# A change to a kernel

A Trainium2 kernel in raw Bass. Each change is traced through the code before it is run; then its result is given, and at the end why.

## The inputs

The reference program's inputs, by name, type and shape:

~~~text
x: float32 [4096, 128]
adj: float32 [4096, 4096]
L0_gnn_h0: float32 [4096, 128]
L0_gnn_a: float32 [256, 1]
L0_gnn_temp: float32 [5]
L1_gnn_weight: float32 [128, 128]
L1_gnn_bias: float32 [128]
L2_gnn_gcn_w: float32 [128, 128]
L2_gnn_gcn_b: float32 [128]
L2_gnn_ln_g: float32 [128]
L2_gnn_ln_b: float32 [128]
L2_gnn_w_in: float32 [128, 512]
L2_gnn_conv_w: float32 [256, 4]
L2_gnn_conv_b: float32 [256]
L2_gnn_w_xp: float32 [256, 40]
L2_gnn_w_dt: float32 [8, 256]
L2_gnn_b_dt: float32 [256]
L2_gnn_A_log: float32 [256, 16]
L2_gnn_D_skip: float32 [256]
L2_gnn_w_out: float32 [256, 128]
L3_gnn_W: float32 [128, 128]
L3_gnn_B: float32 [128]
~~~

## The kernel

This version passes the check below. Parts that the changes do not touch are left out, as marked.

~~~python
from contextlib import ExitStack
import concourse.bass as bass
from concourse import mybir
ALU = mybir.AluOpType
ACT = mybir.ActivationFunctionType
AX_X = mybir.AxisListType.X
F32, BF16, F16 = mybir.dt.float32, mybir.dt.bfloat16, mybir.dt.float16
F8, U8, I32 = mybir.dt.float8e4, mybir.dt.uint8, mybir.dt.int32
RMAX = bass.bass_isa.ReduceOp.max
P = 128
N = 4096
D = 128
NT = N // P
BANK = 512
COLS = D + 3
ALPHA = 0.2
THRESH = 1e-6
EPS = 1e-5
SUMSCALE = 16384.0
HALFMAX = 30000.0
ROWNORM = 11.32
SPREAD = 14.0
DI = 256
NH = DI // P
DS = 16
DTR = 8
KC = 4
T = 1024
NCH = N // T
TB = T // BANK
TPC = T // P
class Chain:
    def __init__(self, eng, sem):
        self.eng, self.sem, self.start, self.per = eng, sem, 0, None
    def begin(self, idx=0, per=None):
        self.idx, self.k = idx, 0
        self.per = self.per if per is None else per
    def __call__(self, ins):
        self.k += 1
        ins.then_inc(self.sem, 1)
        at = self.start + self.k
        if self.per is not None:
            at = at + self.idx * self.per
        self.eng.wait_ge(self.sem, at)
    def end(self):
        if self.per is None:
            self.per = self.k
        assert self.per == self.k
    def close(self, n=1):
        self.start += n * self.per
        self.per = None
def build(nc, A, out):
    ctx = ExitStack()
    with ctx:
        ctx.enter_context(nc.allow_non_contiguous_dma(reason="a few small vectors go to one element a partition"))
        sb = lambda n, s, d: ctx.enter_context(nc.sbuf_tensor(n, s, d))
        sem = lambda n: ctx.enter_context(nc.semaphore(n))
        xs = sb("xs", [P, NT, D], F32)
        feat = sb("feat", [P, NT, D], F32)
        y1 = sb("y1", [P, NT, 2 * COLS], F16)
        y2 = sb("y2", [P, NT, 2 * COLS], F16)
# ... lines 62 to 66 left out
        s1T = sb("s1T", [P, 2, N], F8)
        s2T = sb("s2T", [P, 2, N], F8)
# ... lines 69 to 74 left out
        coe = sb("coe", [P, 5], F32)
# ... lines 76 to 96 left out
        EE = sb("EE", [P, 2, NT], F32)
# ... lines 98 to 103 left out
        dsc = sb("dsc", [P, NT], F32)
        rden = sb("rden", [P, NT], F32)
        rsum = sb("rsum", [P, NT], F32)
        k2 = sb("k2", [P, NT], F32)
        g1 = sb("g1", [P, NT], F32)
        g2 = sb("g2", [P, NT], F32)
        sc = sb("sc", [P, 48], F32)
        stat = sb("stat", [P, 4], F32)
        red = sb("red", [P, 4], F32)
        ta = sb("ta", [P, 2, 2 * COLS], F32)
        tb = sb("tb", [P, 2 * COLS], F32)
        tc = sb("tc", [P, COLS + 9], F32)
        h0t = sb("h0t", [P, 2, D], F32)
# ... lines 117 to 124 left out
        xn = sb("xn", [P, 2, D], F32)
# ... lines 126 to 129 left out
        PS = ctx.enter_context(nc.psum_tensor("PS", [P, 8, BANK], F32))
        stS = nc.dram_tensor("scratch_s1T", [NT, P, N], U8).ap()
        stM = nc.dram_tensor("scratch_mT", [NT, P, N], U8).ap()
        f2d = nc.dram_tensor("scratch_f2", [1, N], F32).ap()
        bcd = nc.dram_tensor("scratch_bc", [2 * DS, N], F32).ap()
# ... lines 135 to 139 left out
        S = {n: sem(n) for n in (
# ... lines 141 to 150 left out
        def passed(eng):
            eng.sem_inc(S["pad"], 1)
        def rows(ap):
            return ap.rearrange("p a n -> p (a n)").bitcast(F32)[:, 0:4 * T].rearrange("p (k t) -> p k t", t=T)
# ... lines 155 to 163 left out
        BC = adjt[:, :, :].rearrange("p a n -> p (a n)").rearrange("p (s k t) -> p s k t", k=2, t=T)
        NB = 4
# ... lines 166 to 169 left out
        PER = NH * DS
        CR = {"m_h": 2, "m_dBu": NH * NB, "m_hC": NH * NB, "m_st": 4, "m_y": 2, "m_yg": 2 * NH, "m_o": 2, "m_yo": 2, "m_x3": 2,
              "m_bcS": 16, "m_out": 32}
        PE_AHEAD = {4: range(16), 8: [16], 9: [17], 10: [18], 11: [19], 14: [20], 15: [21], 18: [22], 19: [23]}
        ACT_AHEAD = {7: [0, 1], 12: [2, 3], 17: [4], **{20 + k // 2: [5 + k - 1, 5 + k] for k in range(1, 10, 2)}}
        DVE_AHEAD = {27 + k: [k] for k in range(4)}
        SYNC_AHEAD = 12
        EARLY = 4
        assert min(*PE_AHEAD, *ACT_AHEAD, *DVE_AHEAD) >= EARLY
        def halves(ap, a):
            if isinstance(a, int):
                return ap[:, NH * (a % 2):NH * (a % 2) + NH, :]
            return ap[:, bass.ds((a & 1) * NH, NH), :]
        def half(ap, a, h):
            if isinstance(a, int):
                return ap[:, NH * (a % 2) + h, :]
            return ap[:, bass.ds((a & 1) * NH + h, 1), :].rearrange("p o t -> p (o t)")
        def chunks(eng, ahead, parts, steps, tail, c0):
            for k in range(parts):
                ahead(k, c0, 0)
            steps(c0, 0, 0, EARLY, True)
            def chunk(c, a, more):
                steps(c, a, EARLY, PER, more)
                tail(c, a, more, lambda: steps(c + 1, a + 1, 0, EARLY, True) if more else None)
            with eng.Fori(0, NCH - 1) as a:
                chunk(a + c0 if c0 else a, a, True)
            chunk(c0 + NCH - 1, NCH - 1, False)
        def bank2(b):
            return PS[:, b:b + TB, :].rearrange("p b n -> p (b n)")
        def mamba_sync(q, c0):
            def ahead(k, c, a):
                q.wait_ge(S["m_dbcE"], c + 1)
                passed(q)
                q.dma_start(bcd[:, bass.ds(a * T, T)], dbcs[DTR:DTR + 2 * DS, :]).then_inc(S["m_bcS"], 16)
            def steps(c, a, lo, hi, more):
                if lo == 0:
                    q.wait_ge(S["m_bcS"], c * 16 + (CR["m_bcS"] + 16))
                for n in range(NB if lo else 0, DS if lo else NB):
                    q.wait_ge(S["m_dBu"], c * PER + NH * (n + 1))
                    q.wait_ge(S["m_hC"], c * PER + NH * (n + 1))
                    passed(q)
                    q.dma_start(BC[:, n % NB, :, :], bcd.rearrange("(k n) t -> n k t", k=2)[n, :, bass.ds(a * T, T)].partition_broadcast(P)).then_inc(S[f"m_BC{n % NB}"], 16)
                    if more and n == SYNC_AHEAD:
                        ahead(0, c + 1, a + 1)
            def tail(c, a, more, early):
                early()
                if not c0:
                    q.wait_ge(S["m_x3"], c + (CR["m_x3"] + 1))
                    passed(q)
                    q.dma_start(out.rearrange("(t p) d -> p t d", p=P)[:, bass.ds(a * TPC, TPC), :], zo).then_inc(S["m_out"], 16)
            chunks(q, ahead, 1, steps, tail, c0)
# ... lines 221 to 252 left out
            def steps(c, a, lo, hi, more):
                for i in range(lo, hi):
                    if more:
                        for k in PE_AHEAD.get(i, ()):
                            ahead(k, c + 1, a + 1)
                    h = i % NH
                    if i == 0:
                        p.wait_ge(S["m_yg"], c * NH + CR["m_yg"])
                    p.wait_ge(S["m_hC"], c * PER + (CR["m_hC"] + i + 1))
                    for b in range(TB):
                        ins = p.matmul(PS[:, TB * h + b, :], idf[:], hC[:, i % 2, b * BANK:(b + 1) * BANK], start=(i < NH), stop=(i >= PER - NH))
                    ins.then_inc(S["m_y"], 1)
            def tail(c, a, more, early):
                p.wait_ge(S["m_sp"], c * NH + (2 * NH if more else NH))
                p.wait_ge(S["m_yg"], c * NH + (CR["m_yg"] + NH))
                for t in range(TPC):
                    for h in range(NH):
                        ins = p.matmul(PS[:, 6 + t // 4, t % 4 * D:t % 4 * D + D], yg[:, h, t * P:(t + 1) * P], wout[:, h, :], start=(h == 0), stop=(h == NH - 1))
                ins.then_inc(S["m_yo"], 1)
                early()
            chunks(p, ahead, 24, steps, tail, c0)
        def mamba_scalar(s, ch, c0):
            def ahead(k, c, a):
# ... lines 276 to 291 left out
                else:
                    h, j = (k - 5) // 5, (k - 5) % 5
                    v_, w = bank2(4 + TB * h), half(dtu4, a, h)
                    if j == 0:
                        if h == 0:
                            ch.begin(a, 4 * NH)
                            s.wait_ge(S["m_x3"], c + (CR["m_x3"] - 1))
                            if not c0:
                                s.wait_ge(S["m_out"], c * 16 + (CR["m_out"] - 16))
                        s.wait_ge(S["m_dt"], c * NH + h + 1)
                        ch(s.activation(ex[:, h, :], v_, ACT.Abs, bias=bdt[:, h:h + 1]))
# ... lines 303 to 310 left out
                    else:
                        if h == 0:
                            s.wait_ge(S["m_dt"], c * NH + NH)
                            s.wait_ge(S["m_bcS"], c * 16 + (CR["m_bcS"] + 16))
                        passed(s)
                        s.activation(lnw[:, h, :], w, ACT.Ln).then_inc(S["m_sp"], 1)
                        if h == NH - 1:
                            ch.end()
            def steps(c, a, lo, hi, more):
                for i in range(lo, hi):
                    n, h = i // NH, i % NH
                    if i == 0:
                        s.wait_ge(S["m_dtu"], c + 1)
                    s.wait_ge(S["m_h"], c * PER + (i + 1))
                    passed(s)
                    s.activation(dA[:, i % 2, :], half(dt4, a, h), ACT.Exp, scale=Aneg[:, h, n:n + 1]).then_inc(S["m_dA"], 1)
                    if more:
                        for k in ACT_AHEAD.get(i, ()):
                            ahead(k, c + 1, a + 1)
            def tail(c, a, more, early):
                early()
                for r in range(1 if c0 else 2):
                    s.wait_ge(S["m_var"], (c - c0 if c0 else c) * (1 if c0 else 2) + (2 * NCH if c0 else 0) + r + 1)
                    s.activation(rstd8[:], mv8[:, :, 1], ACT.Sqrt, bias=sc[:, 12:13]).then_inc(S["m_std"], 1)
            chunks(s, ahead, 15, steps, tail, c0)
            ch.close(NCH)
        def mamba_gpsimd(g, c0):
            def steps(c, a, lo, hi, more):
                g.wait_ge(S["m_dtu"], c + 1)
                for i in range(lo, hi):
                    n, h = i // NH, i % NH
                    if h == 0:
                        g.wait_ge(S[f"m_BC{n % NB}"], c * (16 * DS // NB) + 16 * (n // NB + 1))
                    g.wait_ge(S["m_h"], c * PER + (i + 1))
                    passed(g)
                    g.tensor_tensor(dBu[:, i % 2, :], half(dtu4, a, h), BC[:, n % NB, 0, :], ALU.mult).then_inc(S["m_dBu"], 1)
            chunks(g, None, 0, steps, lambda c, a, more, early: early(), c0)
        def mamba_vector(v, ct, c0):
# ... lines 349 to 362 left out
            def steps(c, a, lo, hi, more):
                def readout(i):
                    n, h = i // NH, i % NH
                    v.wait_ge(S["m_h"], c * PER + (CR["m_h"] + i + 1))
                    v.tensor_copy(state[:, i:i + 1], hh[:, i % 4, T - 1:T]).then_inc(S["m_st"], 1)
                    if h == 0:
                        v.wait_ge(S[f"m_BC{n % NB}"], c * (16 * DS // NB) + 16 * (n // NB + 1))
                    v.wait_ge(S["m_y"], c * PER + (i + 1))
                    v.tensor_tensor(hC[:, i % 2, :], hh[:, i % 4, :], BC[:, n % NB, 1, :], ALU.mult).then_inc(S["m_hC"], 1)
                for i in range(lo, hi):
                    v.wait_ge(S["m_dA"], c * PER + i + 1)
                    v.wait_ge(S["m_dBu"], c * PER + (CR["m_dBu"] + i + 1))
                    v.wait_ge(S["m_st"], c * PER + (i + 1))
                    v.wait_ge(S["m_hC"], c * PER + (CR["m_hC"] + i - 3))
                    v.tensor_tensor_scan(hh[:, i % 4, :], dA[:, i % 2, :], dBu[:, i % 2, :], state[:, i:i + 1], ALU.mult, ALU.add).then_inc(S["m_h"], 1)
                    if more:
# ... lines 379 to 383 left out
            def tail(c, a, more, early):
                ct.begin(a, 1 + NH + 3 * (1 if c0 else 2))
                v.wait_ge(S["m_y"], c * PER + (CR["m_y"] + PER))
                for h in range(NH):
                    u_ = half(u4, a, h)
# ... lines 389 to 391 left out
                r = xs[:, bass.ds(a * TPC, TPC), :]
                v.wait_ge(S["m_yo"], c + (CR["m_yo"] + 1))
                ct(v.tensor_tensor(zt, PS[:, 6:8, :].rearrange("p b (t d) -> p (b t) d", d=D), r, ALU.add))
                v.sem_inc(S["m_o"], 1)
                for k in range(1 if c0 else 2):
# ... lines 397 to 402 left out
                    ins.then_inc(S["m_var"], 1)
                    v.wait_ge(S["m_std"], (c - c0 if c0 else c) * (1 if c0 else 2) + (2 * NCH if c0 else 0) + k + 1)
                    ct(v.reciprocal(rstd8[:], rstd8[:]))
                    for t in range(TPC):
# ... lines 407 to 417 left out
        GT = s1r[:, :, :].rearrange("p a n -> p (a n)").bitcast(F32)
        KEYS1, KEYS2, CONV, GCN, DIST = range(5)
        ASKS = [2, 2, 1, 1, 3]
        RHS = [xs, feat, feat, feat, feat]
        STEPS = [17, 14, 7, 6, 9]
        NEG = -9000000000000000.0
        def if_general(eng, body):
            eng.wait_ge(S["s_flag"], 1)
            r = eng.value_load(flag[0:1, 0:1])
            with eng.If(r > 0):
                eng.drain().then_inc(S["g_bar"], 1)
                eng.wait_ge(S["g_bar"], 5)
                body(eng)
        def general_sync(q):
            q.dma_start(xs[:, :, :], A["x"].rearrange("(t p) d -> p t d", p=P)).then_inc(S["g_in"], 16)
            q.dma_start(f2row[:, 0:N], f2d[0].partition_broadcast(P)).then_inc(S["g_in"], 16)
            q.dma_start(W3[:], A["L3_gnn_W"]).then_inc(S["g_in"], 16)
            q.dma_start(b3row[:], A["L3_gnn_B"].partition_broadcast(P)).then_inc(S["g_in"], 16)
            for m in range(5):
                if m == DIST:
                    mamba_sync(q, NCH)
                with q.Fori(0, NT) as it:
                    q.wait_ge(S["g_end"], it + (1 + m * NT))
                    passed(q)
                    if m == KEYS2:
                        q.dma_start(h0t[:, 0, :], h0_rows[bass.ds(it, 1)].rearrange("o p d -> (o p) d")).then_inc(S["g_adj"], 16)
                    q.dma_start(A0, adj_rows[bass.ds(it, 1)].rearrange("o p n -> (o p) n")).then_inc(S["g_adj"], 16)
                    if m == DIST:
                        q.wait_ge(S["g_fin"], it + 2)
                        passed(q)
                        q.dma_start(out_rows[bass.ds(it, 1)].rearrange("o p d -> (o p) d"), outt[:, 0, :]).then_inc(S["g_out"], 16)
            q.wait_ge(S["g_out"], 16 * NT)
        def general_pe(p):
            def product(m):
                with p.Fori(0, NT) as it:
                    p.wait_ge(S["g_rows"], it + (1 + m * NT))
                    for g in range(8):
                        if g >= 2:
                            p.wait_ge(S["g_trE"], it * 8 + (8 * m * NT + g - 1))
                        for k in range(4):
                            j = 4 * g + k
                            src = A0 if m in (CONV, GCN) else A1
                            ins = p.transpose(PS[:, 4 + g % 2, k * P:(k + 1) * P], src[:, j * P:(j + 1) * P], idf[:])
# ... lines 461 to 465 left out
                    if m == GCN:
                        p.wait_ge(S["g_hx"], it + 1)
                        p.transpose(PS[:, 6, 0:P], xn[:, 0, :], idf[:]).then_inc(S["g_hT"], 1)
            def project(k, W):
                with p.Fori(0, NT) as t:
                    p.wait_ge(S["g_px"], t + (1 + k * NT))
                    p.transpose(PS[:, 4, 0:P], xn[:, 0, :], idf[:]).then_inc(S["g_pT"], 1)
                    p.wait_ge(S["g_pE"], t + (1 + k * NT))
                    p.matmul(PS[:, 5, 0:D], xTt[:, 0, :], W[:], start=True, stop=True).then_inc(S["g_py"], 1)
# ... lines 475 to 484 left out
        def general_scalar(s, ch):
# ... lines 486 to 488 left out
                    def asked():
                        asks[0] += 1
                        s.wait_ge(S["g_ask"], it * ASKS[m] + asks[0])
# ... lines 492 to 511 left out
            def project(k):
                with s.Fori(0, NT) as t:
                    s.wait_ge(S["g_pT"], t + (1 + k * NT))
                    s.activation(xTt[:, 0, :], PS[:, 4, 0:P], ACT.Copy).then_inc(S["g_pE"], 1)
            product(KEYS1)
            product(KEYS2)
            s.wait_ge(S["g_fin"], 1)
            s.activation(dsc[:], dinv[:], ACT.Sqrt).then_inc(S["g_std"], 1)
            project(0)
            product(CONV)
# ... lines 522 to 526 left out
        def general_gpsimd(g):
            mamba_gpsimd(g, NCH)
        def general_vector(v, ct, norm):
            row = lambda ap, t: ap[:, bass.ds(t, 1), :].rearrange("p o d -> p (o d)")
            z = tb[:, 0:D]
# ... lines 532 to 537 left out
                    def ask(ins):
                        asks[0] += 1
                        ins.then_inc(S["g_ask"], 1)
                        v.wait_ge(S["g_did"], it * ASKS[m] + (base + asks[0]))
# ... lines 542 to 654 left out
        block = ctx.enter_context(nc.Block())
        def tiles(eng, step, n=NT, lag=0):
            head = 4 if lag else 2
            for it in range(head):
                step(it, it % 2, it)
            with eng.Fori(head // 2, n // 2) as i:
                step(i * 2, 0, None)
                step(i * 2 + 1, 1, None)
            for it in range(n, n + lag):
                step(it, it % 2, it)
        @block.sync
        def _(q):
            q.dma_start(xs[:, :, :], A["x"].rearrange("(t p) d -> p t d", p=P)).then_inc(S["s_x"], 16)
            q.dma_start(acol[:], A["L0_gnn_a"].rearrange("(k d) o -> d (k o)", k=2)).then_inc(S["s_x"], 16)
            q.dma_start(adjt[:, 0, :], adj_rows[0]).then_inc(S["adj0"], 16)
# ... lines 670 to 692 left out
            def step(it, par, static):
                q.wait_ge(S["a_s1E"], 4 * (it + 1))
                passed(q)
                q.dma_start(stS[bass.ds(it, 1)].rearrange("o p n -> (o p) n"), s1T[:, par, :].bitcast(U8)).then_inc(S[f"a_stS{par}"], 16)
                q.dma_start(stM[bass.ds(it, 1)].rearrange("o p n -> (o p) n"), mT[:, par, :].bitcast(U8)).then_inc(S[f"a_stM{par}"], 16)
                if static is None or static < NT - 2:
                    q.wait_ge(S["a_s1"], it + 1)
                    passed(q)
                    q.dma_start(adjt[:, par, :], adj_rows[bass.ds(it + 2, 1)].rearrange("o p n -> (o p) n")).then_inc(S[f"adj{par}"], 16)
# ... lines 702 to 711 left out
            def step(it, par, static):
                if static == 0:
                    q.wait_ge(S["a_prod"], NT)
                    q.wait_ge(S["a_s2"], NT)
                elif static == 1:
                    pass
                else:
                    q.wait_ge(S["b_prod"], it - 1)
                passed(q)
                q.dma_start(s1T[:, par, :].bitcast(U8), stS[bass.ds(it, 1)].rearrange("o p n -> (o p) n")).then_inc(S[f"b_ldS{par}"], 16)
                q.dma_start(mT[:, par, :].bitcast(U8), stM[bass.ds(it, 1)].rearrange("o p n -> (o p) n")).then_inc(S[f"b_ldM{par}"], 16)
                if static is None or static >= 2:
                    q.wait_ge(S["b_x1"], it - 1)
                passed(q)
                q.dma_start(h0t[:, par, :], h0_rows[bass.ds(it, 1)].rearrange("o p d -> (o p) d")).then_inc(S[f"b_h{par}"], 16)
            tiles(q, step)
            for st, prev in (("c", "b"), ("d", "c")):
                def step(it, par, static):
                    if static == 0:
                        q.wait_ge(S[prev + "_prod"], NT)
                    elif static != 1:
                        q.wait_ge(S[st + "_prod"], it - 1)
                    passed(q)
                    q.dma_start(mT[:, par, :].bitcast(U8), stM[bass.ds(it, 1)].rearrange("o p n -> (o p) n")).then_inc(S[f"{st}_ldM{par}"], 16)
                tiles(q, step)
            mamba_sync(q, 0)
            q.wait_ge(S["m_out"], CR["m_out"] + 16 * NCH)
            q.wait_ge(S["s_f2d"], 16)
            if_general(q, general_sync)
        @block.tensor
        def _(p):
            p.wait_ge(S["s_id"], 4)
            p.wait_ge(S["s_x"], 32)
            for t in range(NT):
                g = t // 4
                if t % 4 == 0 and g >= 2:
                    p.wait_ge(S["s_xT"], g - 1)
                ins = p.transpose(PS[:, g % 2, (t % 4) * P:(t % 4 + 1) * P], xs[:, t, :], idf[:])
                if t % 4 == 3:
                    ins.then_inc(S["s_tr0"], 1)
            p.wait_ge(S["s_xT"], NT // 4)
            p.wait_ge(S["s_col"], 1)
            for b in range(8):
                ins = p.matmul(PS[:, b, :], a2rep[:], xT[:, b * BANK:(b + 1) * BANK], start=True, stop=True)
                ins.then_inc(S["s_f"], 1)
            p.wait_ge(S["s_fc"], 8)
            for t in range(NT):
                ins = p.matmul(PS[:, 0, 2 * t:2 * t + 2], xT[:, t * P:(t + 1) * P], acol[:], start=True, stop=True)
            ins.then_inc(S["s_f"], 1)
            p.wait_ge(S["p_w"], 1)
            p.matmul(PS[:, 1, 0:2 * D], ones[:], tb[:, 0:2 * D], start=True, stop=True).then_inc(S["s_f"], 1)
            p.wait_ge(S["s_y0"], 1)
            def step(it, par, static):
                if static is None or static < NT:
                    p.wait_ge(S[f"adj{par}"], 16 * (it // 2 + 1) if static is not None else 16 * (it - par) // 2 + 16)
                    for g in range(8):
                        if static != 0 or g >= 2:
                            p.wait_ge(S["a_adjE"], 8 * it + g - 1)
                        for k in range(4):
                            j = 4 * g + k
                            ins = p.transpose(PS[:, 4 + g % 2, k * P:(k + 1) * P], adjt[:, par, j * P:(j + 1) * P], idf[:])
                        ins.then_inc(S["a_adjT"], 1)
                    p.wait_ge(S["a_s1"], it + 1)
                    for g in range(4):
                        if static != 0 or g >= 2:
                            p.wait_ge(S["a_s1E"], 4 * it + g - 1)
                        bank = PS[:, 6 + g % 2, :].bitcast(BF16)
                        for k in range(8):
                            j = 8 * g + k
                            ins = p.transpose(bank[:, k * P:(k + 1) * P], s1r[:, par, j * P:(j + 1) * P], idb[:])
                        ins.then_inc(S["a_s1Tp"], 1)
                if static is None or static >= 1:
                    op = 1 - par
                    p.wait_ge(S["a_s1E"], 4 * it)
                    if static is None or static >= 3:
                        p.wait_ge(S["a_tail"], it - 2)
                    passed(p)
                    for j in range(NT):
                        p.matmul(PS[:, 2 * op, 0:2 * COLS], s1T[:, op, j * P:(j + 1) * P], y1[:, j, :], start=(j == 0), stop=(j == NT - 1))
                    p.wait_ge(S["a_s2"], it)
                    passed(p)
                    for j in range(NT):
                        ins = p.matmul(PS[:, 2 * op + 1, 0:2 * COLS], s2T[:, op, j * P:(j + 1) * P], y2[:, j, :], start=(j == 0), stop=(j == NT - 1))
                    ins.then_inc(S["a_prod"], 1)
            tiles(p, step, lag=1)
            def step(it, par, static):
                if static == 0:
                    p.wait_ge(S["a_spl"], NT)
                    p.wait_ge(S["a_low"], NT)
                if static is None or static < NT:
                    p.wait_ge(S[f"b_ldS{par}"], (it - par) * 8 + 16)
                    if static is None or static >= 2:
                        p.wait_ge(S["b_tail"], it - 1)
                    passed(p)
                    for j in range(NT):
                        p.matmul(PS[:, 2 * par, 0:2 * D], s1T[:, par, j * P:(j + 1) * P], y1b[:, j, :], start=(j == 0), stop=(j == NT - 1))
                    p.wait_ge(S["b_s2"], it + 1)
                    passed(p)
                    for j in range(NT):
                        ins = p.matmul(PS[:, 2 * par + 1, 0:2 * D], s2T[:, par, j * P:(j + 1) * P], y2b[:, j, :], start=(j == 0), stop=(j == NT - 1))
                    ins.then_inc(S["b_prod"], 1)
                if static is None or static >= 2:
                    project("b", W1, it - 2, par)
            def project(st, W, t, par):
                p.wait_ge(S[st + "_x1" if st == "b" else st + "_x"], t + 1)
                if st == "d" and t is not None:
                    p.wait_ge(S["d_xTe"], t)
                p.transpose(PS[:, 4, 0:P], xn[:, par, :], idf[:]).then_inc(S[st + "_xTp"], 1)
                if W is not None:
                    p.wait_ge(S[st + "_xTe"], t + 1)
                    p.wait_ge(S[st + "_low"], t)
                    p.matmul(PS[:, 5, 0:D], xTt[:, par, :], W[:], start=True, stop=True).then_inc(S[st + "_y"], 1)
            tiles(p, step, lag=2)
            for st, W, y, prev in (("c", Wg, y1, "b"), ("d", None, y2, "c")):
                def step(it, par, static):
                    if static == 0:
                        p.wait_ge(S[prev + "_hi"], NT)
                        p.wait_ge(S[prev + "_low"], NT)
                    if static is None or static < NT:
                        p.wait_ge(S[f"{st}_ldM{par}"], (it - par) * 8 + 16)
                        if static is None or static >= 2:
                            p.wait_ge(S[st + "_x"], it - 1)
                        passed(p)
                        for j in range(NT):
                            ins = p.matmul(PS[:, par, 0:2 * D], mT[:, par, j * P:(j + 1) * P], y[:, j, 0:2 * D], start=(j == 0), stop=(j == NT - 1))
                        ins.then_inc(S[st + "_prod"], 1)
                    if static is None or static >= 2:
                        project(st, W, it - 2, par)
# ... lines 840 to 844 left out
        def _(g):
# ... lines 846 to 852 left out
            def step(it, par, static):
                g.wait_ge(S["a_s1E"], 4 * it + 4)
                if static is None or static >= 2:
                    g.wait_ge(S["a_prod"], it - 1)
                passed(g)
                g.tensor_tensor(s2T[:, par, :], mT[:, par, :], s1T[:, par, :], ALU.subtract, saturate=False).then_inc(S["a_s2"], 1)
            tiles(g, step)
            g.wait_ge(S["s_red"], 3)
            g.partition_all_reduce(stat[:], red[:], P, RMAX).then_inc(S["s_red"], 1)
            for st, x in (("b", "b_x1"), ("c", "c_x")):
                def step(it, par, static):
                    g.wait_ge(S[x], it + 1)
                    g.tensor_copy(xs[:, bass.ds(it, 1), :].rearrange("p o d -> p (o d)"), xn[:, par, :]).then_inc(S[st + "_cp"], 1)
                tiles(g, step)
            mamba_gpsimd(g, 0)
            if_general(g, general_gpsimd)
        @block.scalar
        def _(s):
# ... lines 871 to 895 left out
            def step(it, par, static):
                if static is None or static < NT:
                    for g in range(8):
                        s.wait_ge(S["a_adjT"], 8 * it + g + 1)
                        if g == 0 and (static is None or static >= 2):
                            s.wait_ge(S[f"a_stM{par}"], (it - par) * 8)
                            s.wait_ge(S["a_s2"], it - 1)
                        passed(s)
                        s.activation(mT[:, par, g * BANK:(g + 1) * BANK], PS[:, 4 + g % 2, :], ACT.Copy, saturate=False).then_inc(S["a_adjE"], 1)
                    for g in range(4):
                        s.wait_ge(S["a_s1Tp"], 4 * it + g + 1)
                        if g == 0 and (static is None or static >= 2):
                            s.wait_ge(S[f"a_stS{par}"], (it - par) * 8)
                            s.wait_ge(S["a_prod"], it - 1)
                        passed(s)
                        s.activation(s1T[:, par, g * 1024:(g + 1) * 1024], PS[:, 6 + g % 2, :].bitcast(BF16), ACT.Copy, saturate=False).then_inc(S["a_s1E"], 1)
                if static is None or static >= 2:
                    t = it - 2
                    s.wait_ge(S["a_prod"], it - 1)
                    if static is None or static >= 4:
                        s.wait_ge(S["a_tail"], it - 3)
                    s.activation(ta[:, par, :], PS[:, 2 * par, 0:2 * COLS], ACT.Copy, scale=Ea[:, bass.ds(t, 1)]).then_inc(S["a_ta"], 1)
                    s.wait_ge(S["a_feat"], it - 1)
                    f = feat[:, bass.ds(t, 1), :].rearrange("p o d -> p (o d)")
                    s.activation(y1b[:, bass.ds(t, 1), 0:D].rearrange("p o d -> p (o d)"), f, ACT.Copy, scale=Es2[:, 0, bass.ds(t, 1)])
                    s.activation(y2b[:, bass.ds(t, 1), 0:D].rearrange("p o d -> p (o d)"), f, ACT.Copy, scale=Es2[:, 1, bass.ds(t, 1)]).then_inc(S["a_spl"], 1)
            tiles(s, step, lag=2)
            s.wait_ge(S["s_ex"], 2)
            s.activation(dsc[:], dinv[:], ACT.Sqrt).then_inc(S["s_exd"], 1)
            def rstd_step(st, t, par):
                s.wait_ge(S[st + "_var"], t + 1)
                s.activation(rstd[:, par:par + 1], mv[:, 1:2], ACT.Sqrt, bias=sc[:, 12:13]).then_inc(S[st + "_std"], 1)
            def evac_xT(st, t, par, scale):
                s.wait_ge(S[st + "_xTp"], t + 1)
                s.activation(xTt[:, par, :], PS[:, 4, 0:P], ACT.Copy).then_inc(S[st + "_xTe"], 1)
                s.wait_ge(S[st + "_y"], t + 1)
            def step(it, par, static):
                if static is None or static < NT:
                    s.wait_ge(S["b_prod"], it + 1)
                    if static is None or static >= 2:
                        s.wait_ge(S["b_tail"], it - 1)
                    s.activation(ta[:, par, 0:2 * D], PS[:, 2 * par, 0:2 * D], ACT.Copy, scale=g1[:, bass.ds(it, 1)]).then_inc(S["b_ta"], 1)
                    rstd_step("b", it, par)
                if static is None or static >= 2:
                    t, op = it - 2, par
                    evac_xT("b", t, op, None)
                    s.activation(y1[:, bass.ds(t, 1), 0:D].rearrange("p o d -> p (o d)"), PS[:, 5, 0:D], ACT.Copy, scale=dsc[:, bass.ds(t, 1)]).then_inc(S["b_hi"], 1)
            tiles(s, step, lag=2)
            def step(it, par, static):
                if static is None or static < NT:
                    s.wait_ge(S["c_prod"], it + 1)
                    if static is None or static >= 2:
                        s.wait_ge(S["c_x"], it - 1)
                    s.activation(ta[:, par, 0:D], PS[:, par, D:2 * D], ACT.Copy).then_inc(S["c_ta"], 1)
                    rstd_step("c", it, par)
                if static is None or static >= 2:
                    t, op = it - 2, par
                    evac_xT("c", t, op, None)
                    s.activation(y2[:, bass.ds(t, 1), 0:D].rearrange("p o d -> p (o d)"), PS[:, 5, 0:D], ACT.Copy, scale=sc[:, 11:12]).then_inc(S["c_hi"], 1)
            tiles(s, step, lag=2)
            def step(it, par, static):
                if static is None or static < NT:
                    s.wait_ge(S["d_prod"], it + 1)
                    if static is None or static >= 2:
                        s.wait_ge(S["d_x"], it - 1)
                    s.activation(ta[:, par, 0:D], PS[:, par, D:2 * D], ACT.Copy, scale=sc[:, 13:14]).then_inc(S["d_ta"], 1)
                    rstd_step("d", it, par)
                if static is None or static >= 2:
                    t = it - 2
                    s.wait_ge(S["d_xTp"], t + 1)
                    s.activation(h2T[:, bass.ds(t * P + 3, P)], PS[:, 4, 0:P], ACT.Identity, scale=lng[:, 0:1], bias=lnb[:, 0:1]).then_inc(S["d_xTe"], 1)
# ... lines 967 to 970 left out
        def _(v):
# ... lines 972 to 1030 left out
            ct = Chain(v, S["g_chain"])
            def row(ap, t):
                return ap[:, bass.ds(t, 1), :].rearrange("p o d -> p (o d)")
            def step(it, par, static):
                if static is None or static < NT:
                    ch.begin(it)
                    v.wait_ge(S[f"adj{par}"], (it - par) * 8 + 16)
                    if static is None or static >= 2:
                        v.wait_ge(S["a_s1Tp"], 4 * (it - 1))
                    ch(v.scalar_tensor_tensor(out=s1r[:, par, :], in0=adjt[:, par, :], scalar=0.0, in1=adjt[:, par, :],
                                              op0=ALU.is_gt, op1=ALU.not_equal, accum_out=cnt[:, bass.ds(it, 1)]))
                    v.scalar_tensor_tensor(out=s1r[:, par, :], in0=f2row[:, 0:N], scalar=nf1[:, bass.ds(it, 1)], in1=adjt[:, par, :],
                                           op0=ALU.is_gt, op1=ALU.mult).then_inc(S["a_s1"], 1)
                    ch.end()
                if static is None or static >= 2:
                    t = it - 2
                    one = lambda ap: ap[:, bass.ds(t, 1)]
                    ct.begin(t)
                    Bq = PS[:, 2 * par + 1, 0:2 * COLS]
                    v.wait_ge(S["a_ta"], it - 1)
                    taq = ta[:, par, :]
                    sq = slice(D + 1, D + 2 + COLS, COLS)
                    ct(v.scalar_tensor_tensor(out=tb[:], in0=Bq, scalar=one(Eb), in1=taq, op0=ALU.mult, op1=ALU.add))
                    ct(v.tensor_scalar(tc[:, 0:2], taq[:, sq], one(Ea), None, ALU.mult))
                    ct(v.scalar_tensor_tensor(out=tc[:, 2:4], in0=Bq[:, sq], scalar=one(Eb2), in1=tc[:, 0:2], op0=ALU.mult, op1=ALU.add))
                    ct(v.tensor_copy(tc[:, 6:7], Bq[:, D + 2:D + 3]))
                    ct(v.tensor_tensor(one(deg), PS[:, 2 * par, D + 2:D + 3], tc[:, 6:7], ALU.add))
                    ct(v.tensor_tensor(tc[:, 4:5], tc[:, 2:3], tc[:, 3:4], ALU.add))
                    v.sem_inc(S["a_tail"], 1)
                    ct(v.tensor_tensor(tc[:, 8:8 + D + 1], tb[:, 0:D + 1], tb[:, COLS:COLS + D + 1], ALU.add))
                    ct(v.reciprocal(one(rden), tc[:, 8 + D:9 + D]))
                    ct(v.tensor_scalar(tc[:, 5:6], tc[:, 4:5], one(rden), 0.5 * SUMSCALE, ALU.mult, ALU.mult))
                    ct(v.tensor_scalar(one(rsum), tc[:, 5:6], one(rden), None, ALU.mult))
                    ct(v.tensor_tensor(tc[:, 4:5], sc[:, 22:23], one(rsum), ALU.subtract))
                    ct(v.tensor_tensor(tc[:, 5:6], sc[:, 4:5], one(rden), ALU.mult))
                    ct(v.tensor_scalar(tb[:, 0:D], row(xs, t), tc[:, 4:5], None, ALU.mult))
                    ct(v.scalar_tensor_tensor(out=tb[:, 0:D], in0=tc[:, 8:8 + D], scalar=tc[:, 5:6], in1=tb[:, 0:D], op0=ALU.mult, op1=ALU.add))
                    ct(v.tensor_scalar(tb[:, D:2 * D], tb[:, 0:D], -THRESH, THRESH, ALU.max, ALU.min))
                    v.tensor_tensor(row(feat, t), tb[:, 0:D], tb[:, D:2 * D], ALU.subtract).then_inc(S["a_feat"], 1)
                    v.wait_ge(S["a_spl"], it - 1)
                    for k, y in ((0, y1b), (1, y2b)):
                        ct(v.scalar_tensor_tensor(out=y[:, bass.ds(t, 1), D:2 * D].rearrange("p o d -> p (o d)"), in0=row(feat, t), scalar=Es2[:, k, bass.ds(t, 1)],
                                                  in1=y[:, bass.ds(t, 1), 0:D].rearrange("p o d -> p (o d)"), op0=ALU.mult, op1=ALU.subtract))
                    v.sem_inc(S["a_low"], 1)
                    ct.end()
# ... lines 1076 to 1085 left out
            v.tensor_scalar(flag[:], stat[:, 0:1], 0.5, None, ALU.is_gt).then_inc(S["s_flag"], 1)
            ct(v.tensor_scalar(g1[:], rden[:], sc[:, 5:6], None, ALU.mult))
            ct(v.tensor_tensor(g2[:], g1[:], Eb[:], ALU.mult))
            ct(v.tensor_tensor(g1[:], g1[:], Ea[:], ALU.mult))
            ct(v.tensor_scalar(k2[:], rsum[:], coe[:, 1:2], sc[:, 25:26], ALU.mult, ALU.add))
            ct(v.tensor_scalar(dinv[:], deg[:], 1.0, None, ALU.add))
            v.sem_inc(S["s_ex"], 1)
            v.wait_ge(S["s_exd"], 2)
            ct(v.reciprocal(dinv[:], dsc[:]))
            ct(v.tensor_scalar(dsc[:], dinv[:], sc[:, 10:11], None, ALU.mult))
            ct(v.tensor_scalar(deg[:], dinv[:], sc[:, 8:9], None, ALU.mult))
            v.sem_inc(S["s_ex"], 1)
            ct.end(); ct.close()
            def norm(st, z, dst, par, inc):
                ct(v.bn_stats(bn6[:], z))
                passed(v)
                v.bn_aggr(mv[:], bn6[:]).then_inc(S[st + "_var"], 1)
                v.wait_ge(S[st + "_std"], inc)
                ct(v.reciprocal(rstd[:, par:par + 1], rstd[:, par:par + 1]))
                return v.tensor_scalar(dst, z, mv[:, 0:1], rstd[:, par:par + 1], ALU.subtract, ALU.mult)
            def stepB(it, par, static):
                one = lambda ap: ap[:, bass.ds(it, 1)]
                if static is None or static < NT:
                    masks(it, par, static)
                    ct.begin(it)
                    v.wait_ge(S["b_ta"], it + 1)
                    ct(v.scalar_tensor_tensor(out=tb[:, 0:2 * D], in0=PS[:, 2 * par + 1, 0:2 * D], scalar=one(g2), in1=ta[:, par, 0:2 * D], op0=ALU.mult, op1=ALU.add))
                    v.sem_inc(S["b_tail"], 1)
                    ct(v.tensor_tensor(tb[:, 0:D], tb[:, 0:D], tb[:, D:2 * D], ALU.add))
                    ct(v.scalar_tensor_tensor(out=tb[:, D:2 * D], in0=tb[:, 0:D], scalar=sc[:, 27:28], in1=row(feat, it), op0=ALU.mult, op1=ALU.add))
                    ct(v.scalar_tensor_tensor(out=tb[:, 0:D], in0=tb[:, 0:D], scalar=coe[:, 1:2], in1=row(xs, it), op0=ALU.mult, op1=ALU.add))
                    ct(v.scalar_tensor_tensor(out=tb[:, 0:D], in0=tb[:, D:2 * D], scalar=one(k2), in1=tb[:, 0:D], op0=ALU.mult, op1=ALU.add))
                    v.wait_ge(S[f"b_h{par}"], (it - par) * 8 + 16)
                    ct(v.scalar_tensor_tensor(out=tb[:, 0:D], in0=h0t[:, par, :], scalar=sc[:, 26:27], in1=tb[:, 0:D], op0=ALU.mult, op1=ALU.add))
                    if static is None or static >= 2:
                        v.wait_ge(S["b_xTp"], it - 1)
                        v.wait_ge(S["b_cp"], it - 1)
                    norm("b", tb[:, 0:D], xn[:, par, :], par, it + 1).then_inc(S["b_x1"], 1)
                    v.wait_ge(S["b_x1"], it + 1)
                    ct.end()
                if static is None or static >= 2:
                    lowpart("b", y1, feat, dsc, it - 2)
            def masks(it, par, static):
                v.wait_ge(S[f"b_ldS{par}"], (it - par) * 8 + 16)
                v.wait_ge(S[f"b_ldM{par}"], (it - par) * 8 + 16)
                if static is None or static >= 2:
                    v.wait_ge(S["b_prod"], it - 1)
                passed(v)
                v.tensor_tensor(s2T[:, par, :], mT[:, par, :], s1T[:, par, :], ALU.subtract, saturate=False).then_inc(S["b_s2"], 1)
            def lowpart(st, y, keep, scale, t):
                v.wait_ge(S[st + "_hi"], t + 1)
                sca = scale[:, bass.ds(t, 1)] if keep is not None else scale
                hi = y[:, bass.ds(t, 1), 0:D].rearrange("p o d -> p (o d)")
                low = y[:, bass.ds(t, 1), D:2 * D].rearrange("p o d -> p (o d)")
                if keep is not None:
                    v.tensor_scalar(row(keep, t), PS[:, 5, 0:D], sca, None, ALU.mult)
                v.scalar_tensor_tensor(out=low, in0=PS[:, 5, 0:D], scalar=sca, in1=hi, op0=ALU.mult, op1=ALU.subtract).then_inc(S[st + "_low"], 1)
            tiles(v, stepB, lag=2)
            ct.close(NT)
            def stepC(it, par, static):
                if static is None or static < NT:
                    ct.begin(it)
                    if static == 0:
                        v.wait_ge(S["b_cp"], NT)
                    v.wait_ge(S["c_ta"], it + 1)
                    ct(v.tensor_tensor(tb[:, 0:D], ta[:, par, 0:D], row(feat, it), ALU.add))
                    ct(v.tensor_tensor(tb[:, 0:D], PS[:, par, 0:D], tb[:, 0:D], ALU.add))
                    ct(v.scalar_tensor_tensor(out=tb[:, 0:D], in0=tb[:, 0:D], scalar=deg[:, bass.ds(it, 1)], in1=row(xs, it), op0=ALU.mult, op1=ALU.add))
                    ct(v.tensor_tensor(tb[:, 0:D], tb[:, 0:D], b1row[:], ALU.add))
                    if static is None or static >= 2:
                        v.wait_ge(S["c_xTp"], it - 1)
                        v.wait_ge(S["c_cp"], it - 1)
                    norm("c", tb[:, 0:D], xn[:, par, :], par, it + 1).then_inc(S["c_x"], 1)
                    v.wait_ge(S["c_x"], it + 1)
                    ct.end()
                if static is None or static >= 2:
                    lowpart("c", y2, None, sc[:, 11:12], it - 2)
            tiles(v, stepC, lag=2)
            ct.close(NT)
            def stepD(it, par, static):
                ct.begin(it)
                v.wait_ge(S["d_ta"], it + 1)
                ct(v.scalar_tensor_tensor(out=tb[:, 0:D], in0=PS[:, par, 0:D], scalar=sc[:, 13:14], in1=ta[:, par, 0:D], op0=ALU.mult, op1=ALU.add))
                ct(v.tensor_tensor(tb[:, 0:D], tb[:, 0:D], bgrow[:], ALU.add))
                ct(v.tensor_scalar(tb[:, 0:D], tb[:, 0:D], 0.0, None, ALU.max))
                if static is None or static >= 2:
                    v.wait_ge(S["d_xTp"], it - 1)
                norm("d", tb[:, 0:D], xn[:, par, :], par, it + 1).then_inc(S["d_x"], 1)
                v.wait_ge(S["d_x"], it + 1)
                ct.end()
# ... lines 1176 to 1185 left out
_INS = ['x', 'adj', 'L0_gnn_h0', 'L0_gnn_a', 'L0_gnn_temp', 'L1_gnn_weight', 'L1_gnn_bias', 'L2_gnn_gcn_w', 'L2_gnn_gcn_b', 'L2_gnn_ln_g', 'L2_gnn_ln_b', 'L2_gnn_w_in', 'L2_gnn_conv_w', 'L2_gnn_conv_b', 'L2_gnn_w_xp', 'L2_gnn_w_dt', 'L2_gnn_b_dt', 'L2_gnn_A_log', 'L2_gnn_D_skip', 'L2_gnn_w_out', 'L3_gnn_W', 'L3_gnn_B']
_OUTS = [((4096, 128), 'float32')]
def kernel(**inputs):
# ... lines 1189 to 1194 left out
    for name in _INS:
        a = _np.ascontiguousarray(inputs[name])
        arrays[f"in_{name}_dram"] = a
        args[name] = nc.dram_tensor(f"in_{name}_dram", a.shape, _mybir.dt.from_np(a.dtype), kind="ExternalInput").ap()
    shape, dtype = _OUTS[0]
    out = nc.dram_tensor("out_0_dram", shape, _mybir.dt.from_np(_np.dtype(dtype)), kind="ExternalOutput").ap()
# ... lines 1201 to 1204 left out
~~~

## The check

Each version is built for the chip and then run in the instruction-level simulator with its race detector on. The run must end, and the outputs must be finite and agree with the reference within bounds. A version can fail by a data race, a semaphore race, a deadlock, NaN or inf, wrong values, a read of memory that it has not written, or a refusal by the build. The simulator fills memory that was never written with NaN and refuses most reads of bytes that still belong to an earlier tile.

## Change 1, to the kernel above

~~~diff
--- before.py
+++ after.py
@@ -436,6 +436,8 @@
             for m in range(5):
                 if m == DIST:
                     mamba_sync(q, NCH)
+                    q.wait_ge(S["m_dBu"], CR["m_dBu"] + 2 * NCH * PER)
+                    q.wait_ge(S["m_hC"], CR["m_hC"] + 2 * NCH * PER)
                 with q.Fori(0, NT) as it:
                     q.wait_ge(S["g_end"], it + (1 + m * NT))
                     passed(q)
@@ -762,17 +764,30 @@
             p.matmul(PS[:, 1, 0:2 * D], ones[:], tb[:, 0:2 * D], start=True, stop=True).then_inc(S["s_f"], 1)
             p.wait_ge(S["s_y0"], 1)
             def step(it, par, static):
-                if static is None or static < NT:
+                new, old = static is None or static < NT, static is None or static >= 1
+                op = 1 - par
+                if new:
                     p.wait_ge(S[f"adj{par}"], 16 * (it // 2 + 1) if static is not None else 16 * (it - par) // 2 + 16)
-                    for g in range(8):
+                for g in range(8):
+                    if new:
                         if static != 0 or g >= 2:
                             p.wait_ge(S["a_adjE"], 8 * it + g - 1)
                         for k in range(4):
                             j = 4 * g + k
                             ins = p.transpose(PS[:, 4 + g % 2, k * P:(k + 1) * P], adjt[:, par, j * P:(j + 1) * P], idf[:])
                         ins.then_inc(S["a_adjT"], 1)
+                    if old:
+                        if g == 0:
+                            p.wait_ge(S["a_s1E"], 4 * it)
+                            if static is None or static >= 3:
+                                p.wait_ge(S["a_tail"], it - 2)
+                            passed(p)
+                        for j in range(4 * g, 4 * g + 4):
+                            p.matmul(PS[:, 2 * op, 0:2 * COLS], s1T[:, op, j * P:(j + 1) * P], y1[:, j, :], start=(j == 0), stop=(j == NT - 1))
+                if new:
                     p.wait_ge(S["a_s1"], it + 1)
-                    for g in range(4):
+                for g in range(4):
+                    if new:
                         if static != 0 or g >= 2:
                             p.wait_ge(S["a_s1E"], 4 * it + g - 1)
                         bank = PS[:, 6 + g % 2, :].bitcast(BF16)
@@ -780,18 +795,13 @@
                             j = 8 * g + k
                             ins = p.transpose(bank[:, k * P:(k + 1) * P], s1r[:, par, j * P:(j + 1) * P], idb[:])
                         ins.then_inc(S["a_s1Tp"], 1)
-                if static is None or static >= 1:
-                    op = 1 - par
-                    p.wait_ge(S["a_s1E"], 4 * it)
-                    if static is None or static >= 3:
-                        p.wait_ge(S["a_tail"], it - 2)
-                    passed(p)
-                    for j in range(NT):
-                        p.matmul(PS[:, 2 * op, 0:2 * COLS], s1T[:, op, j * P:(j + 1) * P], y1[:, j, :], start=(j == 0), stop=(j == NT - 1))
-                    p.wait_ge(S["a_s2"], it)
-                    passed(p)
-                    for j in range(NT):
-                        ins = p.matmul(PS[:, 2 * op + 1, 0:2 * COLS], s2T[:, op, j * P:(j + 1) * P], y2[:, j, :], start=(j == 0), stop=(j == NT - 1))
+                    if old:
+                        if g == 0:
+                            p.wait_ge(S["a_s2"], it)
+                            passed(p)
+                        for j in range(8 * g, 8 * g + 8):
+                            ins = p.matmul(PS[:, 2 * op + 1, 0:2 * COLS], s2T[:, op, j * P:(j + 1) * P], y2[:, j, :], start=(j == 0), stop=(j == NT - 1))
+                if old:
                     ins.then_inc(S["a_prod"], 1)
             tiles(p, step, lag=1)
             def step(it, par, static):
@@ -1105,8 +1115,11 @@
                 return v.tensor_scalar(dst, z, mv[:, 0:1], rstd[:, par:par + 1], ALU.subtract, ALU.mult)
             def stepB(it, par, static):
                 one = lambda ap: ap[:, bass.ds(it, 1)]
+                if static == 0:
+                    masks(0, 0, 0)
                 if static is None or static < NT:
-                    masks(it, par, static)
+                    if static is None or static < NT - 1:
+                        masks(it + 1, 1 - par, None if static is None else static + 1)
                     ct.begin(it)
                     v.wait_ge(S["b_ta"], it + 1)
                     ct(v.scalar_tensor_tensor(out=tb[:, 0:2 * D], in0=PS[:, 2 * par + 1, 0:2 * D], scalar=one(g2), in1=ta[:, par, 0:2 * D], op0=ALU.mult, op1=ALU.add))
~~~

### Trace

1. Hunks in order.
 - general_sync: two waits, on `m_dBu` and `m_hC`, after `mamba_sync(q, NCH)` when m == DIST.
 - Phase A PE step: `new`, `old` and `op` are computed first. Product 1 (bank 2*op, s1T, y1) is cut into 8 groups of 4 matmuls between the adjt transposes (banks 4, 5).
 - Same step: product 2 (bank 2*op+1, s2T, y2) is cut into 4 groups of 8 between the s1r transposes (banks 6, 7). The old block is removed, and `a_prod` is incremented at the end.
 - stepB on the vector engine: `masks(0, 0, 0)` at static 0, then `masks(it + 1, 1 - par, ...)` in place of `masks(it, ...)`. It touches s2T, mT, s1T, `b_ldS*`, `b_ldM*`, `b_prod` and `b_s2`.

2. general_sync waits. The totals asked are `CR["m_dBu"] + 2 * NCH * PER` and the same for `m_hC`. NCH = 4, PER = 32 and the CR entry is NH*NB = 8, so each asks 264. Each chunk gives PER = 32 increments of `m_dBu` through mamba_gpsimd and 32 of `m_hC` through readout, and there are 2*NCH = 8 chunks once the general path runs, so 256. Is the base of 8 really present? `mamba_sync` waits `c * PER + NH * (n + 1)` before reloading slot n % 4. At n = 4, c = 0 that asks 10, and the last reader of slot 0 gives its 2nd increment: 8 + 2 = 10. The base agrees, so 264 is the true final count and the waits can be met.

3. Product 1 at PE step `it`: which waits did it lose? It used to follow `a_s1 >= it+1`, `a_adjE` and part of `a_s1E` for tile it. It keeps `a_s1E >= 4*it` and, from static 3, `a_tail >= it-2`. Data: s1T[op] is tile it-1, whose four evacuations bring `a_s1E` to 4*it. Bank 2*op was last used by tile it-3. Its readers are the scalar copy into ta and the vector's `deg` add, and `v.sem_inc(S["a_tail"], 1)` for t = it-3 makes the count it-2 after both. At it = 5: op = 0, bank 0, tile 4, previous tile 2, wait 3. That is correct.

4. First trips. At it = 0 `old` is false, so no product is issued. At it = 1, op = 0 and bank 0 held prologue results. `a_s1E >= 4` follows scalar step 0, which needs `a_s1Tp`, which PE issues after `a_s1 >= 1`. The vector and scalar prologues precede that on their FIFO queues. The prologue's own readers are partly left out, but `s_y0` plus this chain orders the vector and scalar ones.

5. Can the interleave lock PE against scalar? At it = 5, after transpose group 0, PE waits `a_s1E >= 20`, given by scalar step 4's evacuations, whose transposes PE issued in step 4. `a_tail >= 3` comes from vector step 4, which needs `a_ta >= 3`; scalar step 4 gives it once `a_prod >= 3`, reached in PE step 3. None of these needs PE step 5. For product 2, `a_s2 >= 5` comes from GpSimd step 4, needing `a_s1E >= 20` and `a_prod >= 3`. No cycle appears.

6. Overwrites in phase A. Scalar step it+1 writes s1T[op] after `a_prod >= it`, and GpSimd step it+1 writes s2T[op] after the same count. `a_prod` rises on the last matmul of product 2, and the Trainium skill's TensorE page says matmuls complete in program order, so product 1 is included.

7. Accumulation. Transposes now run between the matmuls of an open group. The Trainium skill's PSUM page limits the clearing of written-bits to the output's own 2 KiB bank. Products use banks 0 to 3 and transposes 4 to 7. The last trip, it = 32, has new false and old true: g runs 0..7 and 0..3, covering j = 0..31 in both, and `ins` is the last matmul. `a_prod` ends at 32.

8. stepB at its start. At static 0, masks(0,0,0) waits `b_ldS0 >= 16`, then masks(1,1,1) waits `b_ldS1 >= 16`. Sync steps 0 and 1 load both tiles after `a_prod >= NT` and `a_s2 >= NT`, which also frees s2T. stepB(1) calls masks(2,0,2): `b_ldS0 >= 32` and `b_prod >= 1`. Sync step 2 needs `b_prod >= 1`; PE step 0 needs `b_s2 >= 1`, already given. This start runs.

9. Middle trip, it = 10, par 0: masks(11, 1, None) waits `b_ldS1 >= (11-1)*8+16 = 96`, six loads of tiles 1,3,...,11. Sync step 11 waits `b_prod >= 10` and, before it, step 10's `b_x1 >= 9`. PE's product for tile 9 needs `b_s2 >= 10`, given by masks(9) in stepB(8). s2T[1] was read by tile 9, and masks waits `b_prod >= 10`. Correct.

10. Last trips. Is the guard `if static is None or static < NT - 1` enough to stop at tile 31? `tiles(v, stepB, lag=2)` has head = 4, so static steps are 0..3. `eng.Fori(head // 2, n // 2)` runs i = 2..15 and calls `step(i * 2 + 1, 1, None)`, so it = 31 arrives with static None. Static 32 and 33 follow. The exclusive upper bound is confirmed by `chunks`, where `Fori(0, NCH - 1)` is followed by a separate chunk NCH-1.

11. At it = 31, par = 1, the guard passes because static is None, and the call is masks(32, 0, None). Its first wait is `b_ldS0 >= (32 - 0)*8 + 16 = 272`. The writer is phase B's sync step under `tiles(q, step)` with lag 0: head 2, Fori(1, 16), tiles 0..31, empty trailing range. Even tiles number 16, each adding 16, so `b_ldS0` stops at 256; `b_ldM0` likewise.

12. Does another increment supply the missing 16? The printed loads in phases c and d use `c_ldM*` and `d_ldM*`. Sync phase c step 0 waits `b_prod >= 32`, which PE can reach because masks(31) ran in stepB(30); sync then loads mT under another semaphore. Nothing shown adds to `b_ldS0` after tile 30. The vector queue stays at this wait, before tile 31's `b_tail` and `b_x1`. Scalar step 31 then waits in rstd_step for `b_var >= 32`, and PE's later project for tile 31 lacks `b_x1`. The run cannot end.

13. Weighing. The phase A interleave and the general-path waits hold. The extra masks call in the last loop trip demands 272 from a semaphore whose total is 256, on every schedule. It blocks before the out-of-range mask would be computed, so the forecast is a hang in phase B at tile 31.

Verdict before the run: it deadlocks (chance of passing: 3 in 100).

### Result

The version deadlocked.

~~~text
DeadlockException: Deadlock detected!
simulate(): machine quiescent with 7 timeline(s) still parked — deadlock:
  The program has branches, so an instruction said to be still to come may never run.
  Core 0: DVE is stuck at I-8133 (EventSemaphore, just before kernel.py:1147): b_ldS0 (Sem139) is 256 and must be >= 272. Everything found on this core that adds to it has run; SP I-170 (DMACopy, kernel.py:723) is the last in program order.
  Core 0: PE is stuck at I-2373 (EventSemaphore, just before kernel.py:833): b_xTe (Sem152) is 29 and must be >= 30. ACT I-5783 (Activation, kernel.py:940) adds 1 on each pass of its loop, and ACT is stuck in that loop at I-5808; 3 more instructions would add to it.
  Core 0: ACT is stuck at I-5808 (Activation, kernel.py:937): b_var (Sem148) is 31 and must be >= 32. DVE I-8090 (BNStatsAggregate, kernel.py:1112) adds 1 on each pass of its loop, and DVE is stuck in that loop at I-8133; 1 more instruction would add to it.
  Core 0: PL is stuck at I-11184 (FusedRegOps, just before kernel.py:875): b_x1 (Sem150) is 31 and must be >= 32. DVE I-8096 (TensorScalarPtr, kernel.py:1115) adds 1 on each pass of its loop, and DVE is stuck in that loop at I-8133; 1 more instruction would add to it.
  Core 0: SP is stuck at I-211 (EventSemaphore, just before kernel.py:737): c_prod (Sem160) is 0 and must be >= 1. PE I-2422 (Matmult, kernel.py:846) would add 1, but comes 43 instructions after I-2373, where PE is stuck; 5 more instructions would add to it.
~~~

## Trying a fix

Steps 10 to 12 found this fault: loop trip `it = 31` has `static` None, so `masks(32, 0, None)` makes DVE ask `b_ldS0 >= 272` against its final 256. ACT's `b_var` and PL's `b_x1`, both 31 against 32, follow from it. Tiles 30 and 31 need static steps.

~~~diff
--- before.py
+++ after.py
@@ -656,12 +656,12 @@
             product(DIST)
         block = ctx.enter_context(nc.Block())
-        def tiles(eng, step, n=NT, lag=0):
+        def tiles(eng, step, n=NT, lag=0, peel=0):
             head = 4 if lag else 2
             for it in range(head):
                 step(it, it % 2, it)
-            with eng.Fori(head // 2, n // 2) as i:
+            with eng.Fori(head // 2, (n - peel) // 2) as i:
                 step(i * 2, 0, None)
                 step(i * 2 + 1, 1, None)
-            for it in range(n, n + lag):
+            for it in range(n - peel, n + lag):
                 step(it, it % 2, it)
         @block.sync
@@ -1154,5 +1154,5 @@
                     v.tensor_scalar(row(keep, t), PS[:, 5, 0:D], sca, None, ALU.mult)
                 v.scalar_tensor_tensor(out=low, in0=PS[:, 5, 0:D], scalar=sca, in1=hi, op0=ALU.mult, op1=ALU.subtract).then_inc(S[st + "_low"], 1)
-            tiles(v, stepB, lag=2)
+            tiles(v, stepB, lag=2, peel=2)
             ct.close(NT)
             def stepC(it, par, static):
~~~

The loop now ends at tile 29, whose call makes masks for tile 30. Static step 30 calls `masks(31, 1, 31)`, asking 256 of `b_ldS1`, which it reaches; static step 31 calls none. `b_s2` still ends at 32 and the chain keeps its per-tile count. Other `tiles` calls keep `peel=0`. The remaining risk is a fault in phases C, D or the general path that the hang hid; the 264 totals in `general_sync` recount correctly. Chance of passing: 88 in 100.

The patched version passed the check.

The run confirms the phase B repair, and on the path that it took the check found no later fault behind the hang; the patched version was not run on a chip. The patch cures the fault: the look-ahead for tiles 1 to 31 stays, and only the call for the nonexistent tile 32 goes. It adds no order and gives up no overlap; only the loop's last trip, `i = 15`, is now written out. The guard needs a static index only at tile 31; tile 30 is peeled with it because one trip makes two tile steps. The `general_sync` waits were not tested alone, so that hunk is not proven.

## Why change 1 failed

The deciding rule is arithmetic in the code: a wait above a semaphore's final total never passes. Before the change, `masks(it, par, static)` asked only for the current tile, so its largest request, at tiles 30 and 31, was 30 * 8 + 16, exactly what sixteen loads per parity supply. A chip would hang too (not run), since the semaphore wait is real and the Trainium skill's page on debugging hangs names unsatisfiable waits as a cause.

The trace in hindsight. Steps 10 and 11 decided it, and they hold. Step 12's chain agrees with ACT and with SP, which got past `b_prod`. It names PE's project for tile 31, which PE does not reach: it already stops in tile 29's project, behind ACT. The phase A interleave (steps 3 to 7) ran to its end, since the stop is in phase B; the patched version keeps it and passes, which settles that doubt in the simulator. Step 2's general-path waits are kept as well, but whether any run took that branch is not shown. Step 4 rested partly on left-out prologue readers.

To carry over. When a step is made to work ahead of its loop index, evaluate the look-ahead guard and its semaphore target on the loop's last trip, also where a helper hides the index from the guard with `static=None`, and compare the target with the producer's final total.
